# A change to a kernel

A Trainium2 kernel in raw Bass. Each change is traced through the code before it is run; then its result is given, and at the end why.

## The inputs

From the reference program:

~~~python
kernel_name = 'mk_seq_postln_d1_jaxref_r8_89a4b8'
~~~

The reference program's inputs, by name, type and shape:

~~~text
L0_attn_x: float32 [32, 256, 128]
L0_attn_Wq: float32 [16, 128, 64]
L0_attn_Wk: float32 [16, 128, 64]
L0_attn_Wv: float32 [16, 128, 64]
L0_attn_bq: float32 [16, 64]
L0_attn_bk: float32 [16, 64]
L0_attn_bv: float32 [16, 64]
L0_attn_Wo: float32 [1024, 128]
L0_attn_bo: float32 [128]
L0_ffn_gamma: float32 [128]
L0_ffn_beta: float32 [128]
L0_ffn_router_w: float32 [8, 128]
L0_ffn_W1: float32 [8, 128, 512]
L0_ffn_W2: float32 [8, 512, 128]
~~~

## The kernel

This version passes the check below. Parts that the changes do not touch are left out, as marked.

~~~python
from contextlib import ExitStack
import concourse.bass as bass
from concourse import mybir
F32 = mybir.dt.float32
F32R = mybir.dt.float32r
BF16 = mybir.dt.bfloat16
U32 = mybir.dt.uint32
I32 = mybir.dt.int32
ALU = mybir.AluOpType
ACT = mybir.ActivationFunctionType
AX = mybir.AxisListType
P = 128
EPS = 1e-5
ROUTER_TEMP = 1.5
MASKED = -1e30
PAIRS = 8
TOP = 2
BLOCKS = 2
ROWS = BLOCKS * P
WBUFS = 4
YBUFS = 4
FIN = 4
NO_TOKEN = 1e6
def postln_block(nc, x, wq, wk, wv, bq, bk, bv, wo, bo, gamma, beta, router_wt, w1, w2, out):
    SEQS, S, D = x.shape
    TILES = S // P
    HD = wq.shape[1]
    HEADS = 2 * PAIRS
    DH = HD // HEADS
    E = router_wt.shape[1]
    HID = w1.shape[1] // E
    CH = HID // P
    assert (S, D, DH, E, CH, TILES) == (256, P, 64, PAIRS, 4, 2)
    QUADS = PAIRS // 2
    LAST = SEQS * QUADS
    SCALE = DH ** -0.5
    TOKENS = SEQS * S
    CAP = TOKENS + ROWS
    TAIL = ROWS + 3 * S
    LINE = D + 5
    TOK, SLOT, GATE, MORE, KEEP = D, D + 1, D + 2, D + 3, D + 4
    NJ = (TOP * TOKENS + E * (ROWS - 1)) // ROWS
    COUNTED = SEQS - 4
    NJ1 = -(-(TOP * COUNTED * S - E * (ROWS - 1)) // ROWS)
    STEPS_PER_EXPERT = -(-TOKENS // ROWS)
    FINS = TOKENS // P // FIN
    queue = nc.dram_tensor("queue", (E * CAP + ROWS, LINE), F32, kind="Internal").ap()
    w1_split = nc.dram_tensor("w1_split", (P, E, 2 * HID), F32, kind="Internal").ap()
    y_tok = nc.dram_tensor("y_tok", (TOP * TOKENS, D), F32, kind="Internal").ap()
    with ExitStack() as ctx:
        def sb(name, shape, dt=F32):
            return ctx.enter_context(nc.sbuf_tensor(name, shape, dt))
        def psum(name, shape):
            return ctx.enter_context(nc.psum_tensor(name, shape, F32))
        def sem(name):
            return ctx.enter_context(nc.semaphore(name))
# ... lines 57 to 84 left out
        empty = sb("empty", [P, TAIL // P, LINE])
        row_no = sb("row_no", [P, BLOCKS])
        two_seqs = sb("two_seqs", [P, TILES])
        eps_sb = sb("eps_sb", [P, FIN])
# ... lines 89 to 95 left out
        qk = sb("qk", [P, 2, 2, S])
        neg_max = sb("neg_max", [P, 2, 2, 2])
        probs = sb("probs", [P, 2, 2, 2, 3 * P])
        sums = sb("sums", [P, 2, 2, 2, 2])
# ... lines 100 to 151 left out
        tab_e = sb("tab_e", [1, NJ], I32)
        m_x = sb("m_x", [P, WBUFS, BLOCKS, LINE])
        m_w1 = sb("m_w1", [P, WBUFS, 2, HID])
        m_w2 = sb("m_w2", [P, E * HID])
        m_xhi = sb("m_xhi", [P, 2, ROWS], F32R)
        m_xlo = sb("m_xlo", [P, 2, ROWS], F32R)
        m_tanh = early_use[:, 9 * HD:9 * HD + CH * ROWS].rearrange("p (c t) -> p c t", c=CH)
        m_h = early_use[:, 10 * HD:10 * HD + 2 * CH * ROWS].rearrange("p (a c t) -> p a c t", a=2, c=CH)
        m_xf = early_use[:, 12 * HD:12 * HD + 2 * ROWS].rearrange("p (a t) -> p a t", a=2)
        m_y = early_use[:, 14 * HD:14 * HD + YBUFS * ROWS].rearrange("p (a b d) -> p a b d", a=YBUFS, b=BLOCKS)
        m_second = sb("m_second", [P, 2, BLOCKS])
        m_dest = sb("m_dest", [P, 2 * YBUFS, BLOCKS], I32)
        m_extra = sb("m_extra", [P, 2, BLOCKS])
        m_gate = sb("m_gate", [P, 4, BLOCKS])
        m_scale = sb("m_scale", [P, 2, BLOCKS])
        m_keep = early_use[:, 13 * HD:13 * HD + 3 * ROWS].rearrange("p (a b d) -> p a b d", a=3, b=BLOCKS)
        f_stats = sb("f_stats", [P, FIN, 6])
        f_mv = sb("f_mv", [P, 2, FIN, 2])
# ... lines 170 to 174 left out
        ps_a = psum("ps_a", [P, 2, 512])
# ... lines 176 to 200 left out
        bo_ready = sem("bo_ready")
        v_ready = sem("v_ready")
        proj_ready = sem("proj_ready")
        xt_ready = sem("xt_ready")
        zt_ready = sem("zt_ready")
        logits_ready = sem("logits_ready")
        ranks_ready = sem("ranks_ready")
        qk_done = sem("qk_done")
        ot_done = sem("ot_done")
        exp_done = sem("exp_done")
        pt_first_done = sem("pt_first_done")
        v_done = sem("v_done")
        xt_hi_done = sem("xt_hi_done")
        xnt_done = sem("xnt_done")
        r_exp_done = sem("r_exp_done")
        max_done = sem("max_done")
        pt_second_done = sem("pt_second_done")
        inv_done = sem("inv_done")
        probs_done = sem("probs_done")
        res_done = sem("res_done")
        xt_lo_done = sem("xt_lo_done")
        stats_done = sem("stats_done")
        mv_done = sem("mv_done")
        r_negmax_done = sem("r_negmax_done")
        r_diff_done = sem("r_diff_done")
        r_top_done = sem("r_top_done")
        r_idx_done = sem("r_idx_done")
        r_idxf_done = sem("r_idxf_done")
        chosen_done = sem("chosen_done")
        chosen_any_done = sem("chosen_any_done")
        ranks_done = sem("ranks_done")
# ... lines 232 to 236 left out
        bv_wide_done = sem("bv_wide_done")
        bo_done = sem("bo_done")
        xb_done = sem("xb_done")
        ln_link = sem("ln_link")
        z_done = sem("z_done")
        keep_done = sem("keep_done")
        t_link = sem("t_link")
        tail_done = sem("tail_done")
        first_table_done = sem("first_table_done")
        table_done = sem("table_done")
        tails_zeroed = sem("tails_zeroed")
        m_x_loaded = [sem("m_x_loaded_%d" % i) for i in range(WBUFS)]
        m_w_loaded = [sem("m_w_loaded_%d" % i) for i in range(WBUFS)]
        m_xt_ready = sem("m_xt_ready")
        m_z_ready = sem("m_z_ready")
        m_rows_ready = sem("m_rows_ready")
        m_xnt_done = sem("m_xnt_done")
        m_xhi_done = sem("m_xhi_done")
        m_xlo_done = sem("m_xlo_done")
        m_tanh_done = sem("m_tanh_done")
        m_h_done = sem("m_h_done")
        m_rows_done = sem("m_rows_done")
        m_second_done = sem("m_second_done")
        m_dest_done = sem("m_dest_done")
        m_extra_done = sem("m_extra_done")
        m_gate_done = sem("m_gate_done")
        m_scale_done = sem("m_scale_done")
        m_keep_done = sem("m_keep_done")
        m_y_sent = [sem("m_y_sent_%d" % i) for i in range(YBUFS)]
        f_y_loaded = [sem("f_y_loaded_%d" % i) for i in range(FINS)]
        f_sum_ready = sem("f_sum_ready")
        f_stats_done = sem("f_stats_done")
        f_mv_done = sem("f_mv_done")
        f_a_done = sem("f_a_done")
        f_r_done = sem("f_r_done")
        f_shift_done = sem("f_shift_done")
        f_out_done = sem("f_out_done")
        f_out_stored = sem("f_out_stored")
        block = ctx.enter_context(nc.Block())
        def expert_out(j, i):
            return (ps_b if j % 2 == 0 else ps_a[:, 1])[:, i * P:(i + 1) * P]
        def logits_at(n):
            if n < SEQS:
                return ps_s[:, 1, 0, 384:384 + TILES * E]
            return ps_a[:, 1, 0:TILES * E] if n == SEQS else ps_f[:, 256:256 + TILES * E]
        def ranks_at(n):
            return ps_s[:, 1, 0, 384:384 + (TILES + 1) * E] if n < SEQS else ps_f[:, 384:384 + (TILES + 1) * E]
        def projection_at(n, i):
            return ps_f[:, 0:D] if n < SEQS else ps_f[:, i * D:(i + 1) * D]
        def f_sum(f):
            return ps_s[:, f // 2 % 2, f % 2, :]
        def sequences(step):
            for n in range(SEQS):
                for q in range(QUADS):
                    step(n, q, n * QUADS + q)
        MID = range(1, SEQS)
        LATE = range(2, SEQS)
        @block.sync
        def _(sp):
            def load_x(n):
                sp.dma_start(x_raw[:, n], x[n].rearrange("(i p) d -> p i d", p=P)).then_inc(x_loaded[n], 16)
# ... lines 298 to 305 left out
            sp.dma_start(queue[E * CAP:E * CAP + ROWS].rearrange("(i p) d -> p i d", p=P),
                         empty[:, 0:BLOCKS]).then_inc(spare_zeroed, 16)
            sp.dma_start(w1_raw, w1.rearrange("p (e c) -> p e c", e=E)).then_inc(w1_loaded, 16)
            sp.dma_start(m_w2[:], w2).then_inc(w2_loaded, 16)
# ... lines 310 to 315 left out
                if q == 3 and 1 <= n <= E:
                    e = n - 1
                    sp.wait_ge(w1_lo_done, e + 1)
                    sp.dma_start(w1_split[:, e], w1_part[:, e % 2].rearrange("p k c -> p (k c)")
                                 ).then_inc(w1_stored[e % 2], 16)
                if q == 3 and n == SEQS - 2:
                    sp.wait_ge(tail_done, 1)
                    for e in range(E):
                        tail = sp.value_load(t_tail[0:1, e:e + 1], min_val=0, max_val=E * CAP - TAIL)
                        sp.dma_start(queue[bass.ds(tail, TAIL), :].rearrange("(p i) d -> p (i d)", p=P),
                                     empty[:].rearrange("p i d -> p (i d)")).then_inc(tails_zeroed, 16)
            sequences(step)
            def load_weights(j):
                buf = j % WBUFS
                if j >= WBUFS:
                    sp.wait_ge(m_rows_ready, j - WBUFS + 1)
                expert = sp.value_load(tab_e[0:1, j:j + 1], min_val=0, max_val=E - 1)
                sp.dma_start(m_w1[:, buf], w1_split[:, bass.ds(expert, 1), :].rearrange("p e (k c) -> p (e k) c", k=2)
                             ).then_inc(m_w_loaded[buf], 16)
            def load_rows(j):
                buf = j % WBUFS
                if j >= WBUFS:
                    sp.wait_ge(m_xt_ready, j - WBUFS + 1)
                    sp.wait_ge(m_gate_done, j - WBUFS + 1)
                    sp.wait_ge(m_keep_done, j - WBUFS + 1)
                row = sp.value_load(tab_x[0:1, j:j + 1], min_val=0, max_val=E * CAP)
                sp.dma_start(m_x[:, buf], queue[bass.ds(row, ROWS), :].rearrange("(i p) d -> p i d", p=P)
                             ).then_inc(m_x_loaded[buf], 16)
            for par in range(2):
                sp.wait_ge(w1_stored[par], E // 2 * 16)
            sp.wait_ge(first_table_done, 1)
# ... lines 347 to 352 left out
            for j in range(NJ):
# ... lines 354 to 358 left out
                if j + 2 < NJ:
                    load_rows(j + 2)
                    load_weights(j + 2)
            for buf in range(YBUFS):
                sp.wait_ge(m_y_sent[buf], ((NJ - 1 - buf) // YBUFS + 1) * BLOCKS * 16)
            y_parts = y_tok.rearrange("(k p f r) d -> k f p (r d)", k=TOP, p=P, f=FINS)
            out_parts = out.rearrange("s t d -> (s t) d").rearrange("(p f r) d -> f p (r d)", p=P, f=FINS)
# ... lines 366 to 373 left out
        def _(pool):
# ... lines 375 to 378 left out
            pool.memset(empty[:], 0.0).then_inc(pool_const, 1)
            pool.iota(row_no[:], [[P, BLOCKS]], base=0, channel_multiplier=1,
                      allow_small_or_imprecise_dtypes=True)
            for par in range(2):
                pool.iota(z[:, par, :, TOK], [[P, TILES]], base=(par - 2) * S, channel_multiplier=1,
                          allow_small_or_imprecise_dtypes=True)
            pool.memset(eps_sb[:], EPS)
            pool.memset(neg_half[:], -0.5)
# ... lines 387 to 390 left out
            pool.iota(expert_no[:], [[1, E]], base=0, channel_multiplier=0,
                      allow_small_or_imprecise_dtypes=True)
            pool.iota(expert_base[:], [[CAP, E]], base=0, channel_multiplier=0,
                      allow_small_or_imprecise_dtypes=True)
            pool.iota(next_slot[:, 0, :], [[CAP, E]], base=0, channel_multiplier=0,
                      allow_small_or_imprecise_dtypes=True)
            pool.iota(step_no[:], [[1, NJ]], base=0, channel_multiplier=0,
                      allow_small_or_imprecise_dtypes=True)
            pool.iota(step_rows[:], [[ROWS, STEPS_PER_EXPERT]], base=0, channel_multiplier=0,
                      allow_small_or_imprecise_dtypes=True)
            pool.wait_ge(pool_const, 5)
            pool.memset(empty[:, :, TOK], NO_TOKEN)
# ... lines 403 to 412 left out
            LINKS = 8
            def norm(n):
# ... lines 415 to 417 left out
                pool.wait_ge(mv_done, n)
                pool.tensor_scalar(ln_b[:], var, 1.0 + EPS, EPS * EPS, ALU.mult, ALU.add).then_inc(ln_link, 1)
                pool.tensor_tensor(ln_negmean[:], mean, neg_one[:, 0:TILES], ALU.mult).then_inc(ln_link, 1)
                pool.tensor_tensor(ln_a[:], var, eps_sb[:, 0:TILES], ALU.add).then_inc(ln_link, 1)
                pool.wait_ge(ln_link, link(3))
# ... lines 423 to 426 left out
                pool.wait_ge(ln_link, link(4))
                pool.tensor_tensor(ln_shift_z[:], ln_negmean[:], ln_r12[:], ALU.mult).then_inc(ln_link, 1)
                pool.wait_ge(ln_link, link(5))
                for i in range(TILES):
                    ins = pool.tensor_scalar(z[:, par, i, 0:D], res[:, i, :], ln_r12[:, i:i + 1],
                                             ln_shift_z[:, i:i + 1], ALU.mult, ALU.add)
                ins.then_inc(z_done, 1)
                pool.tensor_tensor(ln_r1[:], ln_a[:], neg_half[:, 0:TILES], ALU.pow).then_inc(ln_link, 1)
                pool.tensor_tensor(ln_br[:], ln_b[:], ln_r12[:], ALU.mult).then_inc(ln_link, 1)
                pool.wait_ge(ln_link, link(6))
                pool.tensor_tensor(ln_r1neg[:], ln_r1[:], neg_two[:], ALU.mult).then_inc(ln_link, 1)
                pool.wait_ge(ln_link, link(8))
                pool.tensor_tensor(z[:, par, :, KEEP], ln_br[:], ln_r1neg[:], ALU.mult).then_inc(keep_done, 1)
            def slots(n):
                pool.wait_ge(ranks_done, n - 1)
                for i in range(TILES):
                    ins = pool.tensor_tensor(slot_part[:, i], chosen[:, i],
                                             slot_if[:, i].unsqueeze(1).to_broadcast([P, TOP, E]), ALU.mult)
                ins.then_inc(slot_part_done, 1)
                pool.wait_ge(slot_part_done, n - 1)
# ... lines 447 to 464 left out
            def send_tokens(n):
                par = n % 2
                slots(n)
                pool.wait_ge(slots_done, n - 1)
                pool.wait_ge(keep_done, n - 1)
                if n == SEQS - 1:
                    pool.wait_ge(tails_zeroed, 16 * E)
                for i in range(TILES):
                    for k in range(TOP):
                        col = i * TOP + k
                        pool.indirect_dma_start(
                            queue, bass.IndirectOffsetOnAxis(ap=slot_now[:, par, col:col + 1], axis=0),
                            z[:, par, i, :], None).then_inc(tokens_sent[par], 16)
            def rest_of_w1(e):
                pool.wait_ge(w1_hi_done, e + 1)
                if e >= 2:
                    pool.wait_ge(w1_stored[e % 2], e // 2 * 16)
                pool.tensor_tensor(w1_part[:, e % 2, 1].bitcast(F32R), w1_raw[:, e], w1_part[:, e % 2, 0], ALU.subtract
                                  ).then_inc(w1_lo_done, 1)
            def residual_input(n):
                pool.wait_ge(bo_done, 1)
                if n >= 1:
                    pool.wait_ge(res_done, n * TILES)
                pool.wait_ge(x_loaded[n % 2], (n // 2 + 1) * 16)
                for i in range(TILES):
                    ins = pool.tensor_tensor(xb[:, i, :], x_raw[:, n % 2, i, :], bo_sb[:], ALU.add)
                ins.then_inc(xb_done, 1)
            def step(n, q, d):
                if q == 1 and 1 <= n <= E:
                    rest_of_w1(n - 1)
                if q == 3 and n in MID:
                    norm(n)
                if q == 3 and n < SEQS:
                    residual_input(n)
                if q == 3 and n in LATE:
                    send_tokens(n)
            pool.wait_ge(small_loaded, 16 * 5)
            sequences(step)
            norm(SEQS)
            send_tokens(SEQS)
            for j in range(NJ):
                if j == 8:
                    send_tokens(SEQS + 1)
                pool.wait_ge(m_dest_done, j + 1)
                pool.wait_ge(m_rows_done, j + 1)
                for i in range(BLOCKS):
                    pool.indirect_dma_start(
                        y_tok, bass.IndirectOffsetOnAxis(ap=m_dest[:, j % (2 * YBUFS), i:i + 1], axis=0),
                        m_y[:, j % YBUFS, i, :], None, bounds_check=TOP * TOKENS - 1, oob_is_err=False
                    ).then_inc(m_y_sent[j % YBUFS], 16)
            for f in range(FINS):
                par = f % 2
                pool.wait_ge(f_a_done, f + 1)
                if f >= 2:
                    pool.wait_ge(f_out_done, f - 1)
                pool.tensor_tensor(f_r[:, par], f_a[:, par], neg_half[:], ALU.pow).then_inc(f_r_done, 1)
                pool.wait_ge(f_r_done, f + 1)
                pool.tensor_tensor(f_shift[:, par], f_negmean[:, par], f_r[:, par], ALU.mult).then_inc(f_shift_done, 1)
        @block.scalar
        def _(act):
            act.dma_start(bq_raw[:], bq).then_inc(bq_loaded, 16)
            act.dma_start(bk_sb[:], bk).then_inc(bk_loaded, 16)
            for dst, src in ((bv_sb, bv), (bo_sb, bo), (gamma_sb, gamma), (beta_sb, beta), (rw_sb, router_wt)):
                act.dma_start(dst[:], src).then_inc(small_loaded, 16)
            def evacuate_qk(d, pair):
                c = d % QUADS * 2 + pair
                act.wait_ge(qk_ready, d * 2 + pair + 1)
                act.activation(qk[:, pair, 0, :], ps_a[:, pair, 0:S], ACT.Identity, bias=bq_sb[:, c:c + 1])
                act.activation(qk[:, pair, 1, :], ps_a[:, pair, S:2 * S], ACT.Identity, bias=bk_sb[:, c:c + 1]
                               ).then_inc(qk_done, 1)
            def evacuate_second_v(count, half):
                act.wait_ge(v_ready, count)
                act.activation(v[:, 1, half * 512:(half + 1) * 512], ps_f[:], ACT.Copy).then_inc(v_done, 1)
            def exponentials(d, pair, h):
                row = probs[:, d % 2, pair, h, :]
                act.wait_ge(max_done, d * 4 + pair * 2 + h + 1)
                act.activation(row[:, 0:2 * P], row[:, 0:2 * P], ACT.Exp, scale=-1.0,
                               bias=neg_max[:, pair, h, 0:1], accum_out=sums[:, d % 2, pair, h, 0:1])
                act.activation(row[:, 2 * P:3 * P], row[:, 2 * P:3 * P], ACT.Exp, scale=-1.0,
                               bias=neg_max[:, pair, h, 1:2], accum_out=sums[:, d % 2, pair, h, 1:2]
                               ).then_inc(exp_done, 1)
            act.wait_ge(xt_ready, 1)
            act.activation(xt_hi[:, 0, :], ps_f[:, 0:S], ACT.Copy).then_inc(xt_hi_done, 1)
            def round_weights(half, i):
                cols = slice(half * 512, (half + 1) * 512)
                act.wait_ge(attn_w_loaded[half * 3 + i], 16)
                act.activation(wqkv_hi[:, i, cols], wqkv_raw[:, i, cols], ACT.Copy, scale=SCALE if i == 0 else 1.0
                               ).then_inc(attn_w_hi, 1)
            for i in range(3):
                round_weights(0, i)
            act.wait_ge(bk_loaded, 16)
            act.wait_ge(biases_ready, 1)
            evacuate_qk(0, 0)
            evacuate_qk(0, 1)
# ... lines 559 to 561 left out
            def router_exponentials(n):
                act.wait_ge(r_diff_done, n - 1)
                act.activation(r_exp[:], r_diff[:], ACT.Exp, scale=1.0 / ROUTER_TEMP).then_inc(r_exp_done, 1)
            def copy_outputs(d):
                par, first = (d - 2) // QUADS % 2, (d - 2) % QUADS * 2
                act.wait_ge(o_ready, d - 1)
                act.activation(ot[:, par, first:first + 2, :].rearrange("p c t -> p (c t)"), ps_b[:], ACT.Copy
                               ).then_inc(ot_done, 1)
            def first_pt(d):
                act.wait_ge(pt_first_ready, d)
                act.activation(pt[:, 0], ps_s[:, 0, :, 0:3 * P], ACT.Copy).then_inc(pt_first_done, 1)
# ... lines 573 to 617 left out
                if q == 3 and n < SEQS - 1:
                    evacuate_second_v(n * 4 + 4, 1)
            sequences(step)
            def affine(j):
                act.wait_ge(m_xt_ready, j + 1)
                if j >= 2:
                    act.wait_ge(m_xlo_done, j - 1)
                    act.wait_ge(m_z_ready, (j - 1) * 2)
                act.activation(m_xf[:, j % 2, :], ps_a[:, 0, 0:ROWS], ACT.Identity, scale=gamma_sb[:, 0:1],
                               bias=beta_sb[:, 0:1]).then_inc(m_xnt_done, 1)
                act.wait_ge(m_xnt_done, j + 1)
                act.activation(m_xhi[:, j % 2, :], m_xf[:, j % 2, :], ACT.Copy).then_inc(m_xhi_done, 1)
            def keep(j):
                act.wait_ge(m_scale_done, j + 1)
                if j >= 3:
                    act.wait_ge(m_rows_done, j - 2)
                for i in range(BLOCKS):
                    ins = act.activation(m_keep[:, j % 3, i, :], m_x[:, j % WBUFS, i, 0:D], ACT.Copy,
                                         scale=m_scale[:, j % 2, i:i + 1])
                ins.then_inc(m_keep_done, 1)
            affine(0)
            copy_outputs(LAST)
            first_pt(LAST)
            copy_outputs(LAST + 1)
            router_exponentials(SEQS)
            for j in range(NJ):
                if 1 <= j < NJ - 1:
                    affine(j + 1)
                for half in range(2):
                    act.wait_ge(m_z_ready, j * 2 + half + 1)
                    if j >= 1:
                        act.wait_ge(m_h_done, (j - 1) * 2 + half + 1)
                    act.activation(m_tanh[:, 2 * half:2 * half + 2, :], ps_s[:, half, :, 0:ROWS], ACT.Tanh, scale=0.5
                                   ).then_inc(m_tanh_done, 1)
# ... lines 652 to 668 left out
        def _(dve):
            def rest_of_weights(half, i):
                cols = slice(half * 512, (half + 1) * 512)
                dve.wait_ge(attn_w_hi, half * 3 + i + 1)
                if i == 0:
                    ins = dve.scalar_tensor_tensor(out=wqkv_lo[:, 0, cols], in0=wqkv_raw[:, 0, cols], scalar=SCALE,
                                                   in1=wqkv_hi[:, 0, cols].bitcast(F32), op0=ALU.mult, op1=ALU.subtract)
                else:
                    ins = dve.tensor_tensor(wqkv_lo[:, i, cols], wqkv_raw[:, i, cols], wqkv_hi[:, i, cols].bitcast(F32),
                                            ALU.subtract)
                ins.then_inc(attn_w_lo, 1)
            def rest_of_xt(count, par):
                dve.wait_ge(xt_hi_done, count)
                dve.tensor_tensor(xt_lo[:, par, :], ps_f[:, 0:S], xt_hi[:, par, :].bitcast(F32), ALU.subtract
                                  ).then_inc(xt_lo_done, 1)
            dve.wait_ge(bq_loaded, 16)
            dve.tensor_scalar(bq_sb[:], bq_raw[:], SCALE, None, ALU.mult).then_inc(biases_ready, 1)
            rest_of_xt(1, 0)
            rest_of_weights(0, 0)
# ... lines 688 to 692 left out
            def link(ins):
                nonlocal links
                ins.then_inc(t_link, 1)
                links += 1
                dve.wait_ge(t_link, links)
            def cumulate(steps):
                link(dve.tensor_tensor(t_cumpart[:], steps.unsqueeze(1).to_broadcast([P, E, E]), upto[:], ALU.mult))
                link(dve.tensor_reduce(t_cum[:], t_cumpart[:], AX.X, ALU.add))
            def past_experts(first, last):
                n = last - first
                link(dve.tensor_tensor(t_past[:, 0:n], t_cum[:].unsqueeze(1).to_broadcast([P, n, E]),
                                       step_no[:, 0:n].unsqueeze(2).to_broadcast([P, n, E]), ALU.is_le))
            def count_experts(first, last):
                link(dve.tensor_reduce(t_expert[:, first:last], t_past[:, 0:last - first], AX.X, ALU.add))
            def find_offsets(first, last):
                n = last - first
                link(dve.tensor_tensor(t_part[:, 0:n], t_past[:, 0:n], t_jump[:].unsqueeze(1).to_broadcast([P, n, E]),
                                       ALU.mult))
                link(dve.tensor_reduce(t_offset[:, first:last], t_part[:, 0:n], AX.X, ALU.add))
            def first_table(part):
# ... lines 713 to 717 left out
                if part == 2:
                    cumulate(t_steps[:])
                    link(dve.tensor_scalar(t_jump[:], t_steps[:], -float(ROWS), float(CAP), ALU.mult, ALU.add))
                if part == 3:
                    past_experts(0, NJ1)
                if part == 4:
                    count_experts(0, NJ1)
                if part == 5:
                    find_offsets(0, NJ1)
                    link(dve.scalar_tensor_tensor(out=t_row[:, 0:NJ1], in0=step_no[:, 0:NJ1], scalar=float(ROWS),
                                                  in1=t_offset[:, 0:NJ1], op0=ALU.mult, op1=ALU.add))
                if part == 6:
                    dve.tensor_scalar(tab_w[:, 0:NJ1], t_expert[0:1, 0:NJ1], float(E - 1), float(HID), ALU.min, ALU.mult)
                    dve.tensor_scalar(tab_e[:, 0:NJ1], t_expert[0:1, 0:NJ1], float(E - 1), None, ALU.min)
                    dve.tensor_scalar(tab_x[:, 0:NJ1], t_row[0:1, 0:NJ1], float(E * CAP), None, ALU.min
                                      ).then_inc(first_table_done, 1)
            def second_table(part):
# ... lines 735 to 746 left out
                if part == 3:
                    link(dve.tensor_tensor(t_skip[:], t_steps[:], t_taken[:, 1:E + 1], ALU.subtract))
                    link(dve.tensor_scalar(t_jump[:], t_skip[:], -float(ROWS), float(CAP), ALU.mult, ALU.add))
                    past_experts(NJ1, NJ)
                    count_experts(NJ1, NJ)
                if part == 4:
                    find_offsets(NJ1, NJ)
                    link(dve.tensor_scalar(t_line[:, NJ1:NJ], step_no[:, 0:NJ - NJ1], t_taken[:, 0:1], float(ROWS),
                                           ALU.add, ALU.mult))
                    link(dve.tensor_tensor(t_row[:, NJ1:NJ], t_line[:, NJ1:NJ], t_offset[:, NJ1:NJ], ALU.add))
                if part == 5:
                    dve.tensor_scalar(tab_w[:, NJ1:NJ], t_expert[0:1, NJ1:NJ], float(E - 1), float(HID), ALU.min,
                                      ALU.mult)
                    dve.tensor_scalar(tab_e[:, NJ1:NJ], t_expert[0:1, NJ1:NJ], float(E - 1), None, ALU.min)
                    dve.tensor_scalar(tab_x[:, NJ1:NJ], t_row[0:1, NJ1:NJ], float(E * CAP), None, ALU.min
                                      ).then_inc(table_done, 1)
            def masked_maximum(d, pair, h):
                row = probs[:, d % 2, pair, h, :]
                dve.tensor_tensor_reduce(out=row[:, 0:2 * P], in0=ps_s[:, pair, h, 0:2 * P],
                                         in1=mask[:].rearrange("p a b -> p (a b)"), scale=-1.0,
                                         scalar=-MASKED, op0=ALU.add, op1=ALU.min,
                                         accum_out=neg_max[:, pair, h, 0:1])
                dve.tensor_tensor_reduce(out=row[:, 2 * P:3 * P], in0=ps_s[:, pair, h, 2 * P:3 * P],
                                         in1=mask[:, 1, :], scale=-1.0, scalar=-MASKED, op0=ALU.add,
                                         op1=ALU.min, accum_out=neg_max[:, pair, h, 1:2]).then_inc(max_done, 1)
            def normalise(d, pair):
                dve.wait_ge(exp_done, d * 4 + pair * 2 + 2)
                dve.reciprocal(inv_sums[:, d % 2, pair], sums[:, d % 2, pair]).then_inc(inv_done, 1)
                dve.wait_ge(inv_done, d * 2 + pair + 1)
                for h in range(2):
                    row = probs[:, d % 2, pair, h, :]
                    dve.tensor_scalar(row[:, 0:2 * P], row[:, 0:2 * P], inv_sums[:, d % 2, pair, h, 0:1], None, ALU.mult)
                    ins = dve.tensor_scalar(row[:, 2 * P:3 * P], row[:, 2 * P:3 * P],
                                            inv_sums[:, d % 2, pair, h, 1:2], None, ALU.mult)
                ins.then_inc(probs_done, 1)
            def evacuate_first_v(count, half):
                dve.wait_ge(v_ready, count)
                dve.tensor_copy(v[:, 0, half * 512:(half + 1) * 512], ps_f[:]).then_inc(v_done, 1)
            def router(n, q):
                if q == 1:
# ... lines 787 to 800 left out
                    dve.scalar_tensor_tensor(
                        out=gates[:], in0=r_top[:, :, 0:TOP], scalar=0.5,
                        in1=r_inv[:].unsqueeze(2).to_broadcast([P, TILES, TOP]), op0=ALU.mult, op1=ALU.mult
                        ).then_inc(gates_done, 1)
                    dve.wait_ge(r_idxf_done, n - 1)
# ... lines 806 to 826 left out
            def keep_counts(n, q):
                if q == 3:
                    dve.wait_ge(ranks_done, n - 1)
                    if n == SEQS - 2:
                        dve.tensor_copy(t_tail[:], next_slot[0:1, (n + 1) % 2, :]).then_inc(tail_done, 1)
                    if n == SEQS - 3:
                        link(dve.scalar_tensor_tensor(out=t_count[:], in0=next_slot[:, (n + 1) % 2, :], scalar=-float(ROWS),
                                                      in1=expert_base[:], op0=ALU.add, op1=ALU.subtract))
            def router_difference(n):
                dve.wait_ge(logits_ready, n - 1)
                logits = logits_at(n).rearrange("p (i e) -> p i e", i=TILES)
                dve.tensor_reduce(r_negmax[:], logits, AX.X, ALU.max, negate=True).then_inc(r_negmax_done, 1)
                dve.wait_ge(r_negmax_done, n - 1)
                dve.tensor_tensor(r_diff[:], logits, r_negmax[:].unsqueeze(2).to_broadcast([P, TILES, E]),
                                  ALU.add).then_inc(r_diff_done, 1)
            def places(n):
                dve.wait_ge(ranks_ready, n - 1)
                if n >= 3:
                    dve.wait_ge(ranks_done, n - 2)
                    dve.wait_ge(slot_part_done, n - 2)
                dve.tensor_tensor(slot_if[:], ranks_at(n)[:, 0:TILES * E].rearrange("p (i e) -> p i e", i=TILES),
                                  next_slot[:, n % 2, :].unsqueeze(1).to_broadcast([P, TILES, E]), ALU.add)
                dve.tensor_tensor(next_slot[:, (n + 1) % 2, :], ranks_at(n)[:, TILES * E:(TILES + 1) * E],
                                  next_slot[:, n % 2, :], ALU.add).then_inc(ranks_done, 1)
            def second_pt(d):
                dve.wait_ge(pt_second_ready, d)
                dve.tensor_copy(pt[:, 1], ps_s[:, 1, :, 0:3 * P]).then_inc(pt_second_done, 1)
            def residual(n, i):
                dve.wait_ge(proj_ready, (n - 1) * TILES + (i + 1 if n < SEQS else TILES))
                if i == 0:
                    dve.wait_ge(xb_done, n)
                    if n >= 2:
                        dve.wait_ge(z_done, n - 1)
                dve.tensor_tensor(res[:, i, :], projection_at(n, i), xb[:, i, :], ALU.add).then_inc(res_done, 1)
# ... lines 861 to 906 left out
            def destinations(j):
                dve.wait_ge(m_x_loaded[j % WBUFS], (j // WBUFS + 1) * 16)
                line = m_x[:, j % WBUFS]
                dve.scalar_tensor_tensor(out=m_second[:, j % 2, :], in0=line[:, :, SLOT], scalar=t_row[:, j:j + 1],
                                         in1=row_no[:], op0=ALU.subtract, op1=ALU.is_equal
                                         ).then_inc(m_second_done, 1)
                dve.wait_ge(m_second_done, j + 1)
                if j >= 2 * YBUFS:
                    dve.wait_ge(m_y_sent[j % YBUFS], (j // YBUFS - 1) * BLOCKS * 16)
                dve.scalar_tensor_tensor(out=m_dest[:, j % (2 * YBUFS), :], in0=m_second[:, j % 2, :], scalar=float(TOKENS),
                                         in1=line[:, :, TOK], op0=ALU.mult, op1=ALU.add).then_inc(m_dest_done, 1)
                if j >= 2:
                    dve.wait_ge(m_keep_done, j - 1)
                dve.scalar_tensor_tensor(out=m_scale[:, j % 2, :], in0=m_second[:, j % 2, :], scalar=1.0,
                                         in1=line[:, :, KEEP], op0=ALU.subtract, op1=ALU.mult
                                         ).then_inc(m_scale_done, 1)
                dve.tensor_tensor(m_extra[:, j % 2, :], m_second[:, j % 2, :], line[:, :, MORE], ALU.mult
                                  ).then_inc(m_extra_done, 1)
                dve.wait_ge(m_extra_done, j + 1)
                dve.tensor_tensor(m_gate[:, j % 4, :], m_extra[:, j % 2, :], line[:, :, GATE], ALU.add
                                  ).then_inc(m_gate_done, 1)
            def rest_of_x(j):
                dve.wait_ge(m_xhi_done, j + 1)
                if j >= 2:
                    dve.wait_ge(m_z_ready, (j - 1) * 2)
                dve.tensor_tensor(m_xlo[:, j % 2, :], m_xf[:, j % 2, :], m_xhi[:, j % 2, :].bitcast(F32), ALU.subtract
                                  ).then_inc(m_xlo_done, 1)
            def rows(j):
                dve.wait_ge(m_rows_ready, j + 1)
                if j >= YBUFS:
                    dve.wait_ge(m_y_sent[j % YBUFS], j // YBUFS * BLOCKS * 16)
                dve.wait_ge(m_gate_done, j + 1)
                dve.wait_ge(m_keep_done, j + 1)
                for i in range(BLOCKS):
                    ins = dve.scalar_tensor_tensor(out=m_y[:, j % YBUFS, i, :], in0=expert_out(j, i),
                                                   scalar=m_gate[:, j % 4, i:i + 1], in1=m_keep[:, j % 3, i, :],
                                                   op0=ALU.mult, op1=ALU.add)
                ins.then_inc(m_rows_done, 1)
            rest_of_x(0)
            second_pt(LAST)
            router_difference(SEQS)
            for j in range(NJ):
                if 2 <= j < NJ - 1:
                    rows(j - 2)
                destinations(j)
                if 1 <= j < NJ - 1:
                    rest_of_x(j + 1)
                for half in range(2):
                    dve.wait_ge(m_tanh_done, j * 2 + half + 1)
                    if j >= 2 and half == 0:
                        dve.wait_ge(m_rows_ready, j - 1)
                    dve.scalar_tensor_tensor(out=m_h[:, j % 2, 2 * half:2 * half + 2, :],
                                             in0=m_tanh[:, 2 * half:2 * half + 2, :], scalar=1.0,
                                             in1=ps_s[:, half, :, 0:ROWS], op0=ALU.add, op1=ALU.mult
                                             ).then_inc(m_h_done, 1)
                if j == 0:
                    rest_of_x(1)
                if j >= NJ - 2:
                    rows(j - 1)
                if j == 0:
                    for i in range(TILES):
                        residual(SEQS, i)
                    variance(SEQS, 2)
                    variance(SEQS, 3)
                    router(SEQS, 1)
                if j == 1:
# ... lines 973 to 982 left out
            for f in range(FINS):
# ... lines 984 to 996 left out
                dve.wait_ge(f_mv_done, f + 1)
                dve.tensor_scalar(f_negmean[:, par], f_mv[:, par, :, 0], -1.0, None, ALU.mult)
                dve.tensor_scalar(f_a[:, par], f_mv[:, par, :, 1], EPS, None, ALU.add).then_inc(f_a_done, 1)
        @block.tensor
        def _(pe):
            def product(dst, terms):
                for i, (lhs, rhs) in enumerate(terms):
                    ins = pe.matmul(dst, lhs, rhs, start=(i == 0), stop=(i == len(terms) - 1))
                return ins
            def split_terms(hi, lo, rhs_hi, rhs_lo):
                return [(hi, rhs_hi), (hi, rhs_lo), (lo, rhs_hi)]
            def qk_projection(par, c, pair):
                cols = slice(c * P, (c + 1) * P)
                for i in range(2):
                    ins = product(ps_a[:, pair, i * S:(i + 1) * S],
                                  split_terms(wqkv_hi[:, i, cols], wqkv_lo[:, i, cols],
                                              xt_hi[:, par, :], xt_lo[:, par, :]))
                ins.then_inc(qk_ready, 1)
            def v_projection(par, half, tile):
                toks, cols = slice(tile * P, (tile + 1) * P), slice(half * 512, (half + 1) * 512)
                product(ps_f[:], split_terms(xt_hi[:, par, toks], xt_lo[:, par, toks], wqkv_hi[:, 2, cols],
                                             wqkv_lo[:, 2, cols])).then_inc(v_ready, 1)
            def scores(pair):
                for h in range(2):
                    r = slice(h * DH, (h + 1) * DH)
                    pe.matmul(ps_s[:, pair, h, 0:2 * P], qk[r, pair, 0, P:2 * P], qk[r, pair, 1, :], start=True, stop=True)
                for h in range(2):
                    r = slice(h * DH, (h + 1) * DH)
                    ins = pe.matmul(ps_s[:, pair, h, 2 * P:3 * P], qk[r, pair, 0, 0:P], qk[r, pair, 1, 0:P], start=False,
                                    stop=True, skip_group_check=True)
                ins.then_inc(scores_ready, 1)
            def attention_output(c, pair):
                for k, dst, src in ((0, slice(0, 2 * P), slice(0, 2 * P)), (1, slice(P, 2 * P), slice(2 * P, 3 * P))):
                    for h in range(2):
                        r = slice(h * DH, (h + 1) * DH)
                        cols = slice(pair * S + dst.start, pair * S + dst.stop)
                        ins = pe.matmul(ps_b[r, cols], v[:, k, c * P + h * DH:c * P + (h + 1) * DH], pt[:, pair, h, src],
                                        start=(k == 0), stop=(k == 1), skip_group_check=True)
                return ins
            def transpose_probs(buf, pair):
                for h in range(2):
                    for dst, src in ((0, 2 * P), (P, 0), (2 * P, P)):
                        ins = pe.transpose(ps_s[:, pair, h, dst:dst + P], probs[:, buf, pair, h, src:src + P], ident[:])
                return ins
            def router_logits(n):
                for i in range(TILES):
                    ins = pe.matmul(logits_at(n)[:, i * E:(i + 1) * E], xnt[:, i * P:(i + 1) * P],
                                    rw_sb[:], start=True, stop=True)
                ins.then_inc(logits_ready, 1)
            def ranks(n):
                first, second, total = (ranks_at(n)[:, i * E:(i + 1) * E] for i in range(3))
                pe.matmul(first, before_bf[:], chosen_any[:, 0, :], start=True, stop=True)
                pe.matmul(second, before_bf[:], chosen_any[:, 1, :], start=True, stop=False)
                pe.matmul(second, ones_bf[:], chosen_any[:, 0, :], start=False, stop=True)
                pe.matmul(total, ones_bf[:], chosen_any[:, 0, :], start=True, stop=False)
                pe.matmul(total, ones_bf[:], chosen_any[:, 1, :], start=False, stop=True
                          ).then_inc(ranks_ready, 1)
            def output_projection(n, i):
                par = (n - 1) % 2
                product(projection_at(n, i), [(ot[:, par, c, i * P:(i + 1) * P], wo_sb[:, c, :]) for c in range(PAIRS)]
                        ).then_inc(proj_ready, 1)
            def transpose_input(n):
                for i in range(TILES):
                    ins = pe.transpose(ps_f[:, i * P:(i + 1) * P], x_raw[:, n % 2, i, :], ident[:])
                ins.then_inc(xt_ready, 1)
            def transpose_x(j):
                pe.wait_ge(m_x_loaded[j % WBUFS], (j // WBUFS + 1) * 16)
                if j >= 1:
                    pe.wait_ge(m_xnt_done, j)
                for i in range(BLOCKS):
                    ins = pe.transpose(ps_a[:, 0, i * P:(i + 1) * P], m_x[:, j % WBUFS, i, 0:D], ident[:])
                ins.then_inc(m_xt_ready, 1)
            def first_filler(n, q):
# ... lines 1070 to 1117 left out
            def step(n, q, d):
# ... lines 1119 to 1147 left out
                if q == 3 and 1 <= n < SEQS - 1:
                    pe.wait_ge(z_done, n)
                    pe.wait_ge(max_done, d * 4 + 4)
                    for i in range(TILES):
                        ins = pe.transpose(ps_s[:, 1, i, 3 * P:4 * P], z[:, (n - 1) % 2, i, 0:D], ident[:])
# ... lines 1153 to 1155 left out
                if 1 <= d <= LAST:
                    pe.wait_ge(probs_done, d * 2 - 1)
                    pe.wait_ge(max_done, min(d * 4 + 2, LAST * 4))
                    transpose_probs((d - 1) % 2, 0).then_inc(pt_first_ready, 1)
                if 1 <= d <= LAST:
                    pe.wait_ge(max_done, min(d * 4 + 4, LAST * 4))
                if q == 3 and 1 <= n < SEQS - 1:
                    pe.wait_ge(xnt_done, n)
# ... lines 1164 to 1183 left out
            def keep_clock(dst, count):
                for i in range(count):
                    pe.matmul(dst, ident[:], ident[:], start=True, stop=True)
            transpose_input(0)
            keep_clock(ps_b[:, 0:P], 6)
# ... lines 1189 to 1192 left out
            sequences(step)
            def hidden(j, chunks=range(CH)):
                pe.wait_ge(m_w_loaded[j % WBUFS], (j // WBUFS + 1) * 16)
                pe.wait_ge(m_xhi_done, j + 1)
                pe.wait_ge(m_xlo_done, j + 1)
                for c in chunks:
                    if j >= 1 and c % 2 == 0:
                        pe.wait_ge(m_h_done, (j - 1) * 2 + c // 2 + 1)
                    hi, lo = (m_w1[:, j % WBUFS, k, c * P:(c + 1) * P].bitcast(F32R) for k in range(2))
                    ins = product(ps_s[:, c // 2, c % 2, 0:ROWS],
                                  split_terms(hi, lo, m_xhi[:, j % 2, :], m_xlo[:, j % 2, :]))
                    if c % 2 == 1:
                        ins.then_inc(m_z_ready, 1)
            def second_layer(j):
                if j in (0, NJ1):
                    pe.wait_ge(first_table_done if j == 0 else table_done, 1)
                return pe.value_load(tab_w[0:1, j:j + 1], min_val=0, max_val=(E - 1) * HID)
            def output(j, col):
                if j >= 2:
                    pe.wait_ge(m_rows_done, j - 1)
                for c in range(CH):
                    if c % 2 == 0:
                        pe.wait_ge(m_h_done, j * 2 + c // 2 + 1)
                    for i in range(BLOCKS):
                        ins = pe.matmul(expert_out(j, i), m_h[:, j % 2, c, i * P:(i + 1) * P],
                                        m_w2[:, bass.ds(col + c * P, P)],
                                        start=(c == 0 and i == 0), stop=(c == CH - 1),
                                        skip_group_check=True)
                ins.then_inc(m_rows_ready, 1)
            def step_outputs(d):
                pe.wait_ge(pt_first_done, d - 1)
                pe.wait_ge(pt_second_done, d - 1)
                pe.wait_ge(ot_done, d - 2)
                for pair in range(2):
                    ins = attention_output((d - 2) % QUADS * 2 + pair, pair)
                ins.then_inc(o_ready, 1)
            pe.wait_ge(v_done, SEQS * 4)
            pe.wait_ge(w2_loaded, 16)
            step_outputs(LAST)
            pe.wait_ge(max_done, LAST * 4)
            pe.wait_ge(probs_done, LAST * 2 - 1)
            pe.wait_ge(xnt_done, SEQS - 1)
            transpose_probs((LAST - 1) % 2, 0).then_inc(pt_first_ready, 1)
            router_logits(SEQS)
# ... lines 1237 to 1240 left out
            step_outputs(LAST + 1)
            hidden(0, range(2, CH))
            col = second_layer(0)
            for j in range(NJ):
# ... lines 1245 to 1284 left out
def kernel(L0_attn_x, L0_attn_Wq, L0_attn_Wk, L0_attn_Wv, L0_attn_bq, L0_attn_bk, L0_attn_bv, L0_attn_Wo,
# ... lines 1286 to 1289 left out
    def columns(a, n):
        a = np.asarray(a)
        return a.reshape(n, P, -1).transpose(1, 0, 2).reshape(P, -1)
    def by_input(w):
        w = np.asarray(w)
        return w.transpose(1, 0, 2).reshape(P, -1)
    ins = {
        "x": L0_attn_x,
        "wq": by_input(L0_attn_Wq), "wk": by_input(L0_attn_Wk), "wv": by_input(L0_attn_Wv),
        "bq": columns(L0_attn_bq, PAIRS), "bk": columns(L0_attn_bk, PAIRS), "bv": columns(L0_attn_bv, PAIRS),
        "wo": columns(L0_attn_Wo, PAIRS),
        "bo": np.broadcast_to(np.asarray(L0_attn_bo), (P, P)),
# ... lines 1302 to 1308 left out
    for name, a in ins.items():
        a = np.ascontiguousarray(a)
        arrays["in_" + name] = a
        args.append(nc.dram_tensor("in_" + name, a.shape, mybir.dt.from_np(a.dtype), kind="ExternalInput").ap())
    shape = arrays["in_x"].shape
    out = nc.dram_tensor("out_x", shape, F32, kind="ExternalOutput").ap()
# ... lines 1315 to 1318 left out
~~~

## The check

Each version is built for the chip and then run in the instruction-level simulator with its race detector on. The run must end, and the outputs must be finite and agree with the reference within bounds. A version can fail by a data race, a semaphore race, a deadlock, NaN or inf, wrong values, a read of memory that it has not written, or a refusal by the build. The simulator fills memory that was never written with NaN and refuses most reads of bytes that still belong to an earlier tile.

## Change 1, to the kernel above

~~~diff
--- before.py
+++ after.py
@@ -249,13 +249,13 @@
         m_w_loaded = [sem("m_w_loaded_%d" % i) for i in range(WBUFS)]
         m_xt_ready = sem("m_xt_ready")
         m_z_ready = sem("m_z_ready")
-        m_rows_ready = sem("m_rows_ready")
+        m_block_ready = [sem("m_block_ready_%d" % i) for i in range(BLOCKS)]
         m_xnt_done = sem("m_xnt_done")
         m_xhi_done = sem("m_xhi_done")
         m_xlo_done = sem("m_xlo_done")
         m_tanh_done = sem("m_tanh_done")
         m_h_done = sem("m_h_done")
-        m_rows_done = sem("m_rows_done")
+        m_block_done = [sem("m_block_done_%d" % i) for i in range(BLOCKS)]
         m_second_done = sem("m_second_done")
         m_dest_done = sem("m_dest_done")
         m_extra_done = sem("m_extra_done")
@@ -328,7 +328,7 @@
             def load_weights(j):
                 buf = j % WBUFS
                 if j >= WBUFS:
-                    sp.wait_ge(m_rows_ready, j - WBUFS + 1)
+                    sp.wait_ge(m_block_ready[BLOCKS - 1], j - WBUFS + 1)
                 expert = sp.value_load(tab_e[0:1, j:j + 1], min_val=0, max_val=E - 1)
                 sp.dma_start(m_w1[:, buf], w1_split[:, bass.ds(expert, 1), :].rearrange("p e (k c) -> p (e k) c", k=2)
                              ).then_inc(m_w_loaded[buf], 16)
@@ -506,8 +506,8 @@
                 if j == 8:
                     send_tokens(SEQS + 1)
                 pool.wait_ge(m_dest_done, j + 1)
-                pool.wait_ge(m_rows_done, j + 1)
                 for i in range(BLOCKS):
+                    pool.wait_ge(m_block_done[i], j + 1)
                     pool.indirect_dma_start(
                         y_tok, bass.IndirectOffsetOnAxis(ap=m_dest[:, j % (2 * YBUFS), i:i + 1], axis=0),
                         m_y[:, j % YBUFS, i, :], None, bounds_check=TOP * TOKENS - 1, oob_is_err=False
@@ -630,7 +630,7 @@
             def keep(j):
                 act.wait_ge(m_scale_done, j + 1)
                 if j >= 3:
-                    act.wait_ge(m_rows_done, j - 2)
+                    act.wait_ge(m_block_done[BLOCKS - 1], j - 2)
                 for i in range(BLOCKS):
                     ins = act.activation(m_keep[:, j % 3, i, :], m_x[:, j % WBUFS, i, 0:D], ACT.Copy,
                                          scale=m_scale[:, j % 2, i:i + 1])
@@ -932,16 +932,15 @@
                 dve.tensor_tensor(m_xlo[:, j % 2, :], m_xf[:, j % 2, :], m_xhi[:, j % 2, :].bitcast(F32), ALU.subtract
                                   ).then_inc(m_xlo_done, 1)
             def rows(j):
-                dve.wait_ge(m_rows_ready, j + 1)
                 if j >= YBUFS:
                     dve.wait_ge(m_y_sent[j % YBUFS], j // YBUFS * BLOCKS * 16)
                 dve.wait_ge(m_gate_done, j + 1)
                 dve.wait_ge(m_keep_done, j + 1)
                 for i in range(BLOCKS):
-                    ins = dve.scalar_tensor_tensor(out=m_y[:, j % YBUFS, i, :], in0=expert_out(j, i),
-                                                   scalar=m_gate[:, j % 4, i:i + 1], in1=m_keep[:, j % 3, i, :],
-                                                   op0=ALU.mult, op1=ALU.add)
-                ins.then_inc(m_rows_done, 1)
+                    dve.wait_ge(m_block_ready[i], j + 1)
+                    dve.scalar_tensor_tensor(out=m_y[:, j % YBUFS, i, :], in0=expert_out(j, i),
+                                             scalar=m_gate[:, j % 4, i:i + 1], in1=m_keep[:, j % 3, i, :],
+                                             op0=ALU.mult, op1=ALU.add).then_inc(m_block_done[i], 1)
             rest_of_x(0)
             second_pt(LAST)
             router_difference(SEQS)
@@ -954,7 +953,7 @@
                 for half in range(2):
                     dve.wait_ge(m_tanh_done, j * 2 + half + 1)
                     if j >= 2 and half == 0:
-                        dve.wait_ge(m_rows_ready, j - 1)
+                        dve.wait_ge(m_block_ready[BLOCKS - 1], j - 1)
                     dve.scalar_tensor_tensor(out=m_h[:, j % 2, 2 * half:2 * half + 2, :],
                                              in0=m_tanh[:, 2 * half:2 * half + 2, :], scalar=1.0,
                                              in1=ps_s[:, half, :, 0:ROWS], op0=ALU.add, op1=ALU.mult
@@ -1209,16 +1208,15 @@
                 return pe.value_load(tab_w[0:1, j:j + 1], min_val=0, max_val=(E - 1) * HID)
             def output(j, col):
                 if j >= 2:
-                    pe.wait_ge(m_rows_done, j - 1)
-                for c in range(CH):
-                    if c % 2 == 0:
-                        pe.wait_ge(m_h_done, j * 2 + c // 2 + 1)
-                    for i in range(BLOCKS):
+                    pe.wait_ge(m_block_done[BLOCKS - 1], j - 1)
+                for i in range(BLOCKS):
+                    for c in range(CH):
+                        if i == 0 and c % 2 == 0:
+                            pe.wait_ge(m_h_done, j * 2 + c // 2 + 1)
                         ins = pe.matmul(expert_out(j, i), m_h[:, j % 2, c, i * P:(i + 1) * P],
                                         m_w2[:, bass.ds(col + c * P, P)],
-                                        start=(c == 0 and i == 0), stop=(c == CH - 1),
-                                        skip_group_check=True)
-                ins.then_inc(m_rows_ready, 1)
+                                        start=(c == 0), stop=(c == CH - 1))
+                    ins.then_inc(m_block_ready[i], 1)
             def step_outputs(d):
                 pe.wait_ge(pt_first_done, d - 1)
                 pe.wait_ge(pt_second_done, d - 1)
~~~

### Trace

1. Hunks in the diff's order.
 - `m_rows_ready` becomes a list `m_block_ready[0..1]`, and `m_rows_done` becomes a list `m_block_done[0..1]`.
 - `load_weights` now waits on `m_block_ready[1]`; it guards `m_w1[:, buf]`.
 - The pool loop's single wait on rows becomes `pool.wait_ge(m_block_done[i], j + 1)` inside `for i`; it guards `m_y[:, j % 4, i]`.
 - `keep` now waits on `m_block_done[1]`; it guards `m_keep[:, j % 3]`.
 - `rows` loses the leading wait on the whole output and waits on `m_block_ready[i]` per block. Each block increments its own `m_block_done[i]`. It reads PSUM through `expert_out(j, i)`.
 - The `m_h` write now waits on `m_block_ready[1]`.
 - `output` turns its loops inside out (block outer, chunk inner), uses `start=(c == 0)`, drops `skip_group_check`, waits on `m_h_done` only for i == 0, and increments `m_block_ready[i]` after each block.

2. Semaphore counts. Each `output(j)` adds 1 to `m_block_ready[0]` and 1 to `m_block_ready[1]`, so after trip j both hold j+1. `rows(j)` waits for j+1 on each. `m_block_done[i]` likewise reaches j+1 after `rows(j)`. One engine increments each of these semaphores, and every step adds 1. That is two more semaphores in total. No wait can be met by a different increment.

3. `load_weights(j)`: `sp.wait_ge(m_block_ready[BLOCKS - 1], j - WBUFS + 1)`. For j=4 the value is 1, so `output(0)` block 1 is complete. The buffer concerned is `m_w1`, read by `hidden(0)`, whose result passed through tanh and `m_h` before `output(0)` could end. This holds as it did with the old count.

4. Pool sends. For j=0, i=0 the DMA starts at `m_block_done[0]` >= 1 and reads `m_y[:, 0, 0, :]`, which the block 0 instruction wrote and completed. Block 1 writes `m_y[:, 0, 1, :]`, disjoint bytes. Reuse at j=4 waits `m_y_sent[0]` >= 1*2*16 = 32, both sends. `m_dest` is guarded by `m_dest_done`, which stays. This part closes.

5. `keep(j)` at j=3 waits `m_block_done[1]` >= 1. Does this cover block 0's read of `m_keep[:, 0, 0]`? Both reads are VectorE instructions; the Trainium skill, PSUM page, gives that queue as strict FIFO, and VectorE starts an instruction after the previous pipe has emptied. The second block's completion follows the first's, so the wait covers both.

6. `output(j)` at j=2 waits `m_block_done[1]` >= 1 before it writes `ps_b` again (j=0 and j=2 both use `ps_b`). By the same FIFO order, both block reads of `rows(0)` are past. For j=3 the same holds on `ps_a[:, 1]`. Closed.

7. `m_h` waits inside `output`. For i=0, c=0 the wait is `m_h_done` >= 2j+1 and for c=2 it is >= 2j+2. Block 1 follows on the same queue after both have been met, so its lhs reads are covered. For reuse, DVE at j=2 waits `m_block_ready[1]` >= 1: the last matmul of `output(0)`, which read `m_h[:, 0]`. TensorE matmuls complete in program order, so block 0's reads are past too.

8. Accumulation flags. Block 0 runs c=0..3 with start at c=0 and stop at c=3; then block 1 starts at c=0. Does the second start destroy block 0's sum? The PSUM page of the Trainium skill says `first_mm` clears the written bits across the bank, not the data. Block 0's group is already complete, so nothing more is added to columns 0:128. The groups no longer interleave, so dropping `skip_group_check` leaves two ordinary groups. The values are right.

9. Bank occupancy. `expert_out(j, i)` is `(ps_b if j % 2 == 0 else ps_a[:, 1])[:, i * P:(i + 1) * P]`. Block 0 is fp32 columns 0:128, bytes 0..511; block 1 is columns 128:256, bytes 512..1023. `ps_a` is `[P, 2, 512]`, so `ps_a[:, 1]` is one 2 KiB bank; `step_outputs` addresses `ps_b` as columns 0..511, also one bank. Both blocks therefore lie in the same bank, and on all 128 partitions.

10. Can VectorE read block 0 while TensorE writes block 1? PE issues the four matmuls of block 0, increments `m_block_ready[0]`, and proceeds with the four of block 1 with no wait between. DVE in `rows(j)` waits `m_block_ready[0]` >= j+1, then reads `expert_out(j, 0)`; the wait on `m_block_ready[1]` comes only after that instruction. Before the change, the single wait for the end of `output(j)` covered both blocks. The earlier wait in the `m_h` code reaches only `output(j-2)` at trip j.

11. Could another chain order them? For a middle trip, `rows(j-2)` runs at DVE trip j, after `m_h` of j-1, which depends on `hidden(j-1)`. If `output(j-2)` precedes `hidden(j-1)` on PE, that chain orders it; the PE loop's body is left out, so middle trips stay undecided. The last trip does not depend on that. Pool requires `m_block_done[i]` >= NJ, so `rows(NJ-1)` must run, in the omitted DVE lines after `m_h(NJ-1)`. `output(NJ-1)` needs that same `m_h`, and there is no later `hidden`. The final phase's loads sit behind the `m_y_sent` waits, hence behind `rows(NJ-1)` itself. So no printed dependency puts block 1 of `output(NJ-1)` before DVE's read of block 0.

12. Timing there: after `m_h(NJ-1)` and `rows(NJ-2)`, if DVE's gate, keep and sent waits are met before PE ends block 0, it stands at `m_block_ready[0]` and is released just as PE begins block 1's four matmuls. The read and the writes overlap in one bank, in all four quadrants. The PSUM page states that a TensorE write against a VectorE read on one bank and quadrant is a collision even at disjoint columns. The passing code respects this elsewhere: `residual` waits for all `TILES` projections when n == SEQS, the case where `projection_at` places the two in different columns of the one bank `ps_f`.

13. Weighing. Counts, buffer reuse, accumulation and sends all close. The remaining fault is the unordered same-bank access of TensorE block 1 writes and VectorE block 0 reads, certain to be unordered at least at the last trip and possibly at most others. Neither a hang nor a wrong sum precedes it. The forecast is a PSUM bank conflict reported as a data race.

Verdict before the run: it fails with a data race (chance of passing: 5 in 100).

### Result

The version failed with a data race.

~~~text
PsumBankConflict: PSUM bank conflict (core 0): DVE READ(ps_a) and the earlier PE WRITE(ps_a) both use PSUM bank 5, partitions 0-31, and nothing orders them: the earlier instruction is PE instruction #6435 and engine DVE is only synchronized with PE instructions through #6431.
Prior Instruction I-24975 :  PE Matmult out=[dt.float32@ps_a_set+640:[[1024, 128], [1, 128]]] in=[dt.float32@m_w2_set:R[PE_tmp_24969][[4096, 128], [1, 128]], dt.float32@f_y_set+12160:[[16384, 128], [1, 128]]] start_tensor_calc=False stop_tensor_calc=True tile_size=(128, 128) tile_position=(0, 0)  update:S[m_block_ready_1]++1
Current Instruction I-14410 : DVE TensorScalarPtr wait:S[m_block_ready_0]>=2 out=[dt.float32@f_y_set+14592:[[16384, 128], [1, 128]]] in=[dt.float32@ps_a_set+512:[[1024, 128], [1, 128]], dt.float32@m_gate_set+2:[[8, 128], [1, 1]], dt.float32@f_y_set+13568:[[16384, 128], [1, 128]]] op0=AluOpType.mult reverse0=False op1=AluOpType.add reverse1=False apply_transpose=False is_tensor_scalar_addr=False is_scalar_tensor_tensor=True is_tensor_tensor_scan=False negate_second_output=False  update:S[m_block_done_0]++1
~~~

## Trying a fix

Step 10 found this fault. The DVE wait is `m_block_ready_0` >= 2, so j = 1; its read starts at `ps_a` 512, while PE #6435 writes 640. DVE is ordered only through #6431, four matmuls earlier. `rows` must wait for both blocks before either read.

~~~diff
--- before.py
+++ after.py
@@ -933,4 +933,5 @@
                                   ).then_inc(m_xlo_done, 1)
             def rows(j):
+                dve.wait_ge(m_block_ready[BLOCKS - 1], j + 1)
                 if j >= YBUFS:
                     dve.wait_ge(m_y_sent[j % YBUFS], j // YBUFS * BLOCKS * 16)
~~~

The added wait orders DVE after the last matmul of `output(j)`, so both reads meet a finished bank. `output(j + 1)` uses the other bank and `output(j + 2)` waits for `m_block_done[1]`. `output(j)` itself never waits for `rows(j)`, so no cycle appears, and the counts match the old single wait. Block-outer matmuls and per-block sends stay. A second fault in the omitted final trips remains a small risk. Chance of passing: 94 in 100.

The patched version passed the check.

The pass confirms that the added wait closes the conflict, and the check reports no second fault; the patched version was not run on a chip. It cures the fault and gives up the overlap of VectorE's block 0 read with TensorE's block 1 writes. Per-block sends stay, and the `m_block_ready[i]` waits in the loop are now redundant. The cause's "`rows` must wait for both blocks before either read" is too strict: what is needed is an order between the block 0 read and the block 1 writes. A wait in `output` on `m_block_done[0]` for j + 1, before block 1's first matmul, would also give one. It is free of deadlock only if nothing that VectorE waits for on its way to `rows(j)` comes after that wait on TensorE. That rests on the left-out PE loop, and this form was not run.

## Why change 1 failed

The deciding rule is in the Trainium skill, PSUM page: two engines may not use one bank and quadrant at once, even at disjoint columns. On a chip an overlap raises `PSUM_COLLISION` and mostly gives the reader wrong data. Before the change, `dve.wait_ge(m_rows_ready, j + 1)` stood ahead of both reads, and `ins.then_inc(m_rows_ready, 1)` followed the last matmul of both blocks.

The trace in hindsight. Steps 9 and 10 decided it: one bank for both blocks, and a wait that covers block 0 only.

Step 5 is false in "VectorE starts an instruction after the previous pipe has emptied": the VectorE page says that an instruction that is not held starts earlier. FIFO order was the usable reason.

Step 11 left middle trips "undecided" because the PE loop is left out. The first run settles one early trip as unordered, j = 1. It stopped there, so step 13's "certain to be unordered at least at the last trip" was not tested, nor was the overlap in time of step 12. The trace named no second fault, and the patched version showed none.

To carry over. When one completion signal for a PSUM result is split into per-block signals, check whether the blocks share a bank and quadrant: disjoint columns do not let one of TensorE, VectorE and ScalarE access one block while another of them accesses the next.
